# A change to a kernel

A Trainium2 kernel in raw Bass. Each change is traced through the code before it is run; then its result is given, and at the end why.

## The inputs

The reference program's inputs, by name, type and shape:

~~~text
x: float32 [12500, 256]
src: int32 [200000]
dst: int32 [200000]
edge_attr3_1x1: float32 [200000, 1, 1]
L0_gnn_W: float32 [256, 256]
L0_gnn_w_att_src: float32 [1, 4, 64]
L0_gnn_w_att_dst: float32 [1, 4, 64]
L0_ffn_router_w1: float32 [256, 128]
L0_ffn_router_b1: float32 [128]
L0_ffn_router_w2: float32 [128, 6]
L0_ffn_router_b2: float32 [6]
L0_ffn_expert_w1: float32 [6, 256, 256]
L0_ffn_expert_b1: float32 [6, 256]
L0_ffn_expert_w2: float32 [6, 256, 256]
L0_ffn_expert_b2: float32 [6, 256]
L0_ffn_expert_w3: float32 [6, 256, 256]
L0_ffn_expert_b3: float32 [6, 256]
~~~

## The kernel

This version passes the check below. Parts that the changes do not touch are left out, as marked.

~~~python
import numpy as np
import concourse.bass as bass
from concourse import mybir
from contextlib import ExitStack
F32 = mybir.dt.float32
BF16 = mybir.dt.bfloat16
I32 = mybir.dt.int32
U16 = mybir.dt.uint16
ALU = mybir.AluOpType
ACT = mybir.ActivationFunctionType
AX = mybir.AxisListType
P = 128
N, D = 12500, 256
HEADS, OUT = 4, 64
E = 200000
GT = 8
GE = GT * P
NG = -(-E // GE)
EP = NG * GE
NB = -(-N // P)
NBD = NB + 1
LASTROWS = N - (NB - 1) * P
NPAIR = NB // 2
ROW = D + HEADS
LINE = D + 2 * HEADS
# ... lines 26 to 31 stand in the diff
HI = CI // 2
NSLOT = NCH * CI
NW = NSLOT + 4
SUMS_AT = 0
LOOK_AT = SUMS_AT + 4 * NW
NODE_AT = LOOK_AT + 2 * NW
READY = NODE_AT + 2 * NW
NIT = NSLOT // HI
DUE = READY + NIT + 2
REL = DUE + NIT + 1
PLAN = REL + NG
HB = 7
NQ = NB // HB
ER = 98
EW = EP // ER
PAD_DST = 99999.0
PAD_16 = 60000.0
EPS = 1e-5
SLOPE = 0.2
SPREAD = 60.0
AR = 16
WAITING = 4
TINY = 1e-37
YW = D + 8
TILE = 2 * P
NT = NBD - 1 + NX - 1
BEYOND = 65536.0
RSQRT_BITS = float(0x5f3759df)
assert NG % RING == 0 and NQ * HB == NB and NQ % 2 == 0 and NCH * CI >= NI and EW == 2 * GE and NB % 2 == 0
def not_negative(engine, into, word):
    engine.reg_alu(into, word, 0, ALU.max)
def identity(nc, ident, done, count):
    nc.gpsimd.memset(ident[:, :], 0.0).then_inc(done, 1)
    nc.gpsimd.wait_ge(done, count + 1)
    nc.gpsimd.affine_select(out=ident[:, :], in_=ident[:, :], compare_op=ALU.not_equal, fill=1.0,
                            base=0, pattern=[[-1, P]], channel_multiplier=1).then_inc(done, 1)
class Steps:
    def __init__(self, engine, sem, base=0):
        self.engine, self.sem, self.base, self.n = engine, sem, base, 0
    def did(self, instruction):
        instruction.then_inc(self.sem, 1)
        self.n += 1
    def settle(self):
        self.engine.wait_ge(self.sem, self.base + self.n)
def layer_norm_steps(nc, st, raw, stats, mv, rs, normed, n, ln_asked, ln_given, nth, free=None):
    dve = nc.vector
    v, r, t = rs
    for i in range(n):
        st.did(dve.bn_stats(stats[:, i, :], raw[:, i, :]))
    st.settle()
    st.did(dve.memset(t[:, 0:n], 0.0))
    for i in range(n):
        st.did(dve.bn_aggr(mv[:, i, :], stats[:, i, :]))
    st.settle()
    dve.tensor_scalar(v[:, 0:n], mv[:, 0:n, 1], EPS, None, ALU.add).then_inc(ln_asked, 1)
    dve.wait_ge(ln_given, nth)
    st.did(dve.tensor_tensor(t[:, 0:n], r[:, 0:n], r[:, 0:n], ALU.mult))
    st.settle()
    st.did(dve.tensor_tensor(t[:, 0:n], t[:, 0:n], v[:, 0:n], ALU.mult))
    st.settle()
    st.did(dve.tensor_scalar(t[:, 0:n], t[:, 0:n], -0.5, 1.5, ALU.mult, ALU.add))
    st.settle()
    st.did(dve.tensor_tensor(t[:, 0:n], t[:, 0:n], r[:, 0:n], ALU.mult))
    if free is not None:
        dve.wait_ge(*free)
    st.settle()
    for i in range(n):
        st.did(dve.tensor_scalar(normed[:, i, :], raw[:, i, :], mv[:, i, 0:1], t[:, i:i + 1],
                                 ALU.subtract, ALU.mult))
def rsqrt_guess(nc, n, v, r, asked, given, between, nth):
    act = nc.scalar
    act.wait_ge(asked, nth)
    act.activation(r[:, 0:n], v[:, 0:n], ACT.Ln).then_inc(between, 1)
    act.wait_ge(between, nth)
    act.activation(r[:, 0:n], r[:, 0:n], ACT.Exp, scale=-0.5).then_inc(given, 1)
def sort_edges(nc, K, edges, sorted_edges):
    NT = EP // P
    with ExitStack() as ctx:
        sb = lambda n, s, d=F32: ctx.enter_context(nc.sbuf_tensor("so_" + n, s, d))
        rows, wide = sb("rows", [ER, 3, EW]), sb("wide", [ER, EW, 4])
# ... lines 112 to 139 left out
        def _(pool):
            unsorted = pool.value_load(K.unsorted[0:1, 0:1], min_val=0, max_val=1)
            with pool.If(unsorted > 0):
# ... lines 143 to 147 left out
                with pool.Fori(0, NT) as t:
                    pool.wait_ge(to_place, t + 1)
                    pool.sem_inc(made, 1)
                    nc.gpsimd.indirect_dma_start(sorted_edges, bass.IndirectOffsetOnAxis(ap=at_i[:, 0:1], axis=0),
# ... lines 152 to 212 left out
def exact_bounds(nc, K, table, sched):
    BIG = 3e38
    with ExitStack() as ctx:
        sb = lambda n, s, d=F32: ctx.enter_context(nc.sbuf_tensor("xb_" + n, s, d))
        rows, drow, idx = sb("rows", [P, GT, LINE]), sb("drow", [P, GE]), sb("idx", [P, GT], I32)
        off, masked = sb("off", [P, GE]), sb("masked", [P, HEADS * P])
        top, most = sb("top", [P, HEADS, GT]), sb("most", [P, HEADS])
        node_max, up = sb("node_max", [P, NBD, HEADS]), sb("up", [P, NBD, HEADS])
        ps = ctx.enter_context(nc.psum_tensor("xb_ps", [P, 512], F32))
        names = ("row_in", "idx_in", "idx_seen", "gathered", "steps", "spread", "masked_", "done")
        row_in, idx_in, idx_seen, gathered, steps, spread, maxed, done = [
# ... lines 224 to 229 left out
        def _(sp):
            far = sp.value_load(K.far_apart[0:1, 0:1], min_val=0, max_val=1)
            reg = sp.alloc_register("xb_sp_g")
            with sp.If(far > 0):
                sp.sem_inc(done, 1)
                with sp.Fori(0, NI) as k:
                    g = word(sp, reg, k, 0, NG - 1)
# ... lines 237 to 241 left out
        def _(pool):
            far = pool.value_load(K.far_apart[0:1, 0:1], min_val=0, max_val=1)
            reg = pool.alloc_register("xb_pool_g")
            with pool.If(far > 0):
                with pool.Fori(0, NI) as k:
                    g = word(pool, reg, k, 0, NG - 1)
                    pool.wait_ge(done, k + 1)
                    pool.sem_inc(idx_seen, 1)
                    nc.gpsimd.tensor_copy(idx[:, :], K.src_col[:, bass.ds(g, 1), :].rearrange("p a j -> p (a j)"))\
# ... lines 251 to 253 left out
                    for j in range(GT):
                        nc.gpsimd.indirect_dma_start(rows[:, j, :], None, table,
                                                     bass.IndirectOffsetOnAxis(ap=idx[:, j:j + 1], axis=0),
                                                     bounds_check=N - 1).then_inc(gathered, 16)
        @block.tensor
        def _(pe):
            far = pe.value_load(K.far_apart[0:1, 0:1], min_val=0, max_val=1)
            with pe.If(far > 0):
                with pe.Fori(0, NI) as k:
                    pe.wait_ge(gathered, 16 * GT * (k + 1))
                    for j in range(GT):
                        if j:
                            pe.wait_ge(maxed, k * GT + j)
# ... lines 267 to 271 left out
        def _(dve):
# ... lines 273 to 275 left out
            with dve.If(far > 0):
# ... lines 277 to 279 left out
                PER = 4 + 2 * GT
                with dve.Fori(0, NI) as k:
# ... lines 282 to 288 left out
                    for j in range(GT):
                        dve.wait_ge(spread, k * GT + j + 1)
# ... lines 291 to 309 left out
def edge_tables(nc, edges, K, sched):
    with ExitStack() as ctx:
# ... lines 312 to 322 left out
        item_cmp, group_cmp, pair_cmp = sb("icmp", [P, 320]), sb("gcmp", [P, NG]), sb("pcmp", [NPAIR, 2 * NCH])
# ... lines 324 to 326 left out
        rel = sb("rel", [1, NG])
        pairs = sb("pairs", [1, 2 * NCH])
# ... lines 329 to 361 left out
        def _(pe):
# ... lines 363 to 384 left out
            nc.tensor.matmul(psB[0:1, 0:NG], ones[0:NB, :], group_cmp[0:NB, :],
# ... lines 386 to 390 left out
            nc.tensor.matmul(psB[0:1, 0:2 * NCH], ones[0:NPAIR, :], pair_cmp[:, :],
                             start=True, stop=True).then_inc(summed, 1)
        @block.vector
        def _(dve):
# ... lines 395 to 409 left out
            for n in range(12):
                a, j0 = n // 4, 4 * (n % 4)
                dve.wait_ge(turned, n + 1)
                out = (K.src_col, K.dst_col, K.dist_col)[a]
                to = out.rearrange("p (q s) j -> p s j q", s=2)[:, j0 // GT, j0 % GT:j0 % GT + 4, :]
# ... lines 415 to 430 left out
            st.did(v.tensor_scalar(group_cmp[0:NB, :], kk[0:NB, 0:NG], first[0:NB, 0:1], None, ALU.is_ge))
# ... lines 432 to 438 left out
            st.did(v.tensor_scalar(flat_g[:, :], flat_g[:, :], 0.0, float(NG - 1), ALU.max, ALU.min))
# ... lines 440 to 445 left out
            st.did(v.scalar_tensor_tensor(rel[:, :], kk[0:1, 0:NG], 1.0, psB[0:1, 0:NG], ALU.add, ALU.add))
# ... lines 447 to 450 left out
            st.did(v.tensor_scalar(pair_cmp[:, :], kk[0:NPAIR, 0:2 * NCH], float(HI), float(HI - 1), ALU.mult, ALU.add))
# ... lines 452 to 456 left out
            st.did(v.tensor_copy(pairs[:, :], psB[0:1, 0:2 * NCH]))
# ... lines 458 to 469 left out
            st.did(v.tensor_copy(tab[:, READY + 1:READY + 2 * NCH], pairs[:, 0:2 * NCH - 1]))
            st.did(v.tensor_scalar(tab[:, DUE + 1:DUE + NIT], pairs[:, 0:NIT - 1], -float(WAITING), 0.0, ALU.add, ALU.max))
            st.did(v.tensor_copy(tab[:, REL + RING:REL + NG], rel[:, 0:NG - RING]))
# ... lines 473 to 476 left out
def lookup_table(nc, K):
    with ExitStack() as ctx:
# ... lines 479 to 484 left out
        steps, asked, turned = [ctx.enter_context(nc.semaphore("lt_" + n)) for n in ("steps", "asked", "turned")]
# ... lines 486 to 525 left out
def constants(nc, K, W, att_src, att_dst):
    with ExitStack() as ctx:
# ... lines 528 to 533 left out
        loaded, made, steps = [ctx.enter_context(nc.semaphore("c_" + n)) for n in names]
# ... lines 535 to 728 left out
                    nc.scalar.activation(K.scores[:, bass.ds(i, 1), :].rearrange("p a b -> p (a b)"),
                                         psF[k][:, D + HEADS:D + 3 * HEADS], ACT.Copy).then_inc(scored, 1)
            rsqrt = lambda q: rsqrt_guess(nc, HB, rs[0], rs[1], asked, given, between, q + 1)
            rsqrt(0)
            make_rows(0, 0, None)
            make_rows(1, 1, None)
            with act.Fori(1, LAST) as it:
                make_rows(2 * it, 0, it)
                make_rows(2 * it + 1, 1, it)
            make_rows(2 * LAST, 0, LAST)
            make_rows(2 * LAST + 1, 1, LAST, more=False)
        @block.tensor
        def _(pe):
            def multiply(q, h, first=0):
                def turn(u):
                    k = (h * HB + u) % 2
                    for c in range(2):
                        t = nc.tensor.transpose(psT[k][:, c * P:(c + 1) * P], xn[h][:, u, c * P:(c + 1) * P],
                                                K.ident[:, :])
                    t.then_inc(turned, 1)
                pe.wait_ge(normed, q + 1)
                turn(0)
                for u in range(HB):
                    i = q * HB + u
                    k = (h * HB + u) % 2
                    if u + 1 < HB:
                        turn(u + 1)
                    pe.wait_ge(copied, i + 1)
                    if u >= 2 or not first:
                        pe.wait_ge(row_made, i - 1)
                        pe.wait_ge(scored, i - 1)
                    for c in range(2):
                        m = nc.tensor.matmul(psF[k][:, 0:D + 3 * HEADS], xT[k][:, c * P:(c + 1) * P], K.wcat[:, c, :],
                                             start=(c == 0), stop=(c == 1))
                    m.then_inc(multiplied, 1)
            multiply(0, 0, first=1)
            multiply(1, 1)
            with pe.Fori(1, LAST) as it:
                multiply(2 * it, 0)
                multiply(2 * it + 1, 1)
            pe.wait_ge(e_compared, 1)
            nc.tensor.matmul(psN[0:1, 0:2], ones[:, :], some[:, :], start=True, stop=True).then_inc(e_counted, 1)
            multiply(2 * LAST, 0)
            multiply(2 * LAST + 1, 1)
def main_stage(nc, K, table, x, sched, ydram, w, out):
    rw1, rb1, rw2, rb2 = w[0:4]
    with ExitStack() as ctx:
        def sb(n, s, d=F32):
            return ctx.enter_context(nc.sbuf_tensor("m_" + n, s, d))
        def sem(n):
            return ctx.enter_context(nc.semaphore("m_" + n))
        rows = sb("rows", [P, RING, GT, LINE])
        drow = sb("drow", [P, RING, GE], U16)
        by_edge = [sb(f"by_edge{i}", [P, GT, P]) for i in range(3)]
        by_node = [sb(f"by_node{i}", [P, GE], BF16) for i in range(3)]
        apart = [sb(f"apart{i}", [P, GE], BF16) for i in range(3)]
        one = sb("one", [P, 1])
        z = [sb(f"z{i}", [P, GT, HEADS]) for i in range(3)]
        e_sum = [sb(f"e_sum{i}", [P, GT, 8]) for i in range(3)]
        e_both = [sb(f"e_both{i}", [P, GT, 8]) for i in range(3)]
        msg = [sb(f"msg{i}", [P, GT, ROW]) for i in range(3)]
        sums = sb("sums", [P, AR, ROW])
        r1, rb = sb("r1", [P, 2, RH]), sb("rb", [P, 1])
        r2 = sb("r2", [P, NX])
        none = sb("none", [P, 2])
        xb, x1 = [sb(n, [P, 2, D]) for n in ("xb", "x1")]
        y = sb("y", [P, 2, YW])
        den, stats, mv = sb("den", [P, 2, HEADS]), sb("stats", [P, 2, 6]), sb("mv", [P, 2, 2])
        var, inv, newton = [sb(n, [P, 2]) for n in ("var", "inv", "newton")]
        yT = sb("yT", [P, 2, 2 * P])
        rhT = sb("rhT", [P, 2 * P])
        plan = sb("plan", [1, PLAN], I32)
        less_base = sb("less_base", [P, NBD])
        look_parts = sb("look_parts", [P, NBD, 24], BF16)
        look_full = sb("look_full", [P, NBD, 8])
        look_rest = sb("look_rest", [P, NBD, 8])
        bank = lambda n: ctx.enter_context(nc.psum_tensor("m_" + n, [P, 512], F32))
        psA = [bank(f"A{i}") for i in range(3)]
        psE = [bank(f"E{i}") for i in range(3)]
        psT, psR = bank("T"), bank("R")
# ... lines 809 to 815 stand in the diff
        scored, exped, weighted = sem("scored"), sem("exped"), sem("weighted")
        summed, added = sem("summed"), sem("added")
        parts_added, both_added, relative = sem("parts_added"), sem("both_added"), sem("relative")
        z_kept, wd_made, slot_free = sem("z_kept"), sem("wd_made"), sem("slot_free")
        asked, given, between = sem("asked"), sem("given"), sem("between")
        plan_in, look_steps = sem("plan_in"), sem("look_steps")
        light_steps, apart_made, node_onehots = sem("light_steps"), sem("apart_made"), sem("node_onehots")
        weights_in, ready = sem("weights_in"), sem("ready")
        x_in, y_made, y_turned, y_copied = sem("x_in"), sem("y_made"), sem("y_turned"), sem("y_copied")
        rh_made, rh_copied, logits, lg_copied = sem("rh_made"), sem("rh_copied"), sem("logits"), sem("lg_copied")
        x1_stored, y_stored = sem("x1_stored"), sem("y_stored")
        block = ctx.enter_context(nc.Block("main"))
        @block.sync
        def _(sp):
            sp.dma_start(plan[:, :], sched).then_inc(plan_in, 16)
            def spread(at, i):
# ... lines 832 to 838 stand in the diff
            for i in range(RING):
                spread(i * GE, i)
            sp.dma_start(r1[:, :, :], rw1.rearrange("(c p) n -> p c n", p=P)).then_inc(weights_in, 16)
            sp.dma_start(r2[:, :], rw2).then_inc(weights_in, 16)
            sp.dma_start(rb[:, :], rb1.rearrange("(p a) -> p a", a=1)).then_inc(weights_in, 16)
            for i in range(RING - 1):
                announce(0, i)
            sp.wait_ge(plan_in, 16)
            regs = [sp.alloc_register(f"sp_rel{i}") for i in range(RING)]
            until = [sp.alloc_register(f"sp_until{i}") for i in range(RING)]
            with sp.Fori(1, NCH) as c:
                sp.load(regs, plan[0:1, bass.ds(c * RING + REL, RING)])
                for r, word in zip(until, regs):
                    not_negative(sp, r, word)
                rel = [sp.snap(r, min_val=1, max_val=NI + 1) for r in until]
                for i in range(RING):
                    at = sp.snap((c * RING + i) * GE)
                    sp.wait_ge(weighted, rel[i])
                    sp.sem_inc(slot_free, 1)
                    spread(at, i)
                    if i:
                        announce(c, i - 1)
                    else:
                        announce(c - 1, RING - 1)
            announce(NCH - 1, RING - 1)
        @block.gpsimd
# ... lines 865 to 881 stand in the diff
            HALF = GT // 2
            CASES = ((0, slice(0, GT)), (1, slice(HALF, GT)), (2, slice(0, HALF)))
            flat = lambda t: t.rearrange("p a n -> p (a n)")
            words = [[dve.alloc_register(f"dve_word{q}{i}") for i in range(4)] for q in range(3)]
            groups = [dve.alloc_register(f"dve_group{q}") for q in range(3)]
            done, ready_pairs, due_pairs, due_word = [dve.alloc_register("dve_" + n) for n in ("done", "ready", "due", "due_word")]
            def fetch(q, k):
                dve.load(words[q], plan[0:1, bass.ds(k * 4 + SUMS_AT, 4)])
                not_negative(dve, groups[q], words[q][1])
            def rows_of(q):
                group = dve.snap(groups[q], min_val=0, max_val=NG - 1)
                return group, rows[:, bass.ds(group % RING, 1), :, :].rearrange("p a j n -> p (a j) n")
            def number_in_block(q):
                block = dve.snap(words[q][2], min_val=0, max_val=NB)
                group = dve.snap(groups[q], min_val=0, max_val=NG - 1)
                v.tensor_scalar(in_block[q], K.dst_col[:, bass.ds(group, 1), :].rearrange("p a j -> p (a j)"),
                                less_base[:, bass.ds(block, 1)], None, ALU.add).then_inc(relative, 1)
            def edge_onehot(k, q):
                half = dve.snap(words[q][3], min_val=0, max_val=2)
                for case, tiles in CASES:
                    with dve.If(half == case):
                        n = tiles.stop - tiles.start
                        dve.wait_ge(relative, k + 1)
                        v.tensor_tensor(by_edge[q][:, tiles, :], in_block[q][:, tiles].unsqueeze(2).broadcast_to([P, n, P]),
                                        K.row[:, :].unsqueeze(1).broadcast_to([P, n, P]), ALU.is_equal)\
                         .then_inc(edge_onehots, 1)
            def add_parts(k, q):
                dve.wait_ge(looked_up, k + 1)
                v.tensor_reduce(e_sum[q][:, :, :], psE[q][:, 0:GT * 24].rearrange("p (j n c) -> p j c n", n=3, c=8),
                                AX.X, ALU.add).then_inc(parts_added, 1)
            def add_score(k, q):
                group, rws = rows_of(q)
                dve.wait_ge(group_ready, group + 1)
                dve.wait_ge(parts_added, k + 1)
                v.tensor_tensor(e_both[q][:, :, :], e_sum[q][:, :, :], rws[:, :, D:LINE], ALU.add).then_inc(both_added, 1)
            def larger_score(k, q):
                dve.wait_ge(both_added, k + 1)
                v.tensor_tensor(z[q][:, :, :], e_both[q][:, :, 0:HEADS], e_both[q][:, :, HEADS:8], ALU.max)\
                 .then_inc(scored, 1)
            def item(k, i):
                after = (i + 1) % 3
                add_parts(k + 1, after)
                add_score(k + 1, after)
                group, rws = rows_of(i)
                dve.wait_ge(exped, k + 1)
                v.tensor_tensor(wd[i], msg[i][:, :, D:ROW], flat(K.dist_col[:, bass.ds(group, 1), :])
                                .unsqueeze(2).broadcast_to([P, GT, HEADS]), ALU.mult).then_inc(wd_made, 1)
                larger_score(k + 1, after)
                half = dve.snap(words[i][3], min_val=0, max_val=2)
                for case, tiles in CASES:
                    with dve.If(half == case):
                        dve.wait_ge(wd_made, k + 1)
                        v.tensor_tensor(
                            msg[i][:, tiles, 0:D].rearrange("p j (h n) -> p j h n", h=HEADS),
                            rws[:, tiles, 0:D].rearrange("p j (h n) -> p j h n", h=HEADS),
                            wd[i][:, tiles, :].unsqueeze(3).broadcast_to([P, tiles.stop - tiles.start, HEADS, OUT]),
                            ALU.mult).then_inc(weighted, 1)
                before = dve.snap(words[i][0], min_val=0, max_val=NB)
                fetch((i + 2) % 3, k + 2)
                number_in_block(after)
                add_sums(k, before, after)
                edge_onehot(k + 1, after)
            def add_sums(k, before, q):
                dve.wait_ge(summed, k + 2)
                dve.wait_ge(added, k + 1)
                to = flat(sums[:, bass.ds(before % AR, 1), :])
                v.tensor_tensor(to, to, psA[q][:, 0:ROW], ALU.add).then_inc(added, 1)
            A_STEPS, L_STEPS = 11, 16
            def take_sums(pair, adds):
                st = Steps(dve, light_steps, pair * L_STEPS)
                both = sums[:, bass.ds((pair % (AR // 2)) * 2, 2), :]
                dve.wait_ge(added, adds)
                st.did(v.tensor_scalar(den[:, :, :], both[:, :, D:ROW], TINY, None, ALU.max))
                st.settle()
                st.did(v.reciprocal(den[:, :, :], den[:, :, :]))
                dve.wait_ge(x1_stored, 16 * (pair + 1))
                st.settle()
                for i in range(2):
                    st.did(v.tensor_tensor(
                        x1[:, i, :].rearrange("p (h n) -> p h n", h=HEADS),
# ... lines 962 to 1054 left out
        def _(act):
# ... lines 1056 to 1068 left out
            def onehot(k, i, early=False):
                g = act.snap(groups[i], min_val=0, max_val=NG - 1)
# ... lines 1071 to 1076 left out
                a.activation(apart[i][:, :], drow[:, bass.ds(g % RING, 1), :].rearrange("p a n -> p (a n)"), ACT.Abs,
# ... lines 1078 to 1180 left out
        def _(pe):
# ... lines 1182 to 1186 left out
            def look_up(k, i, b):
                pe.wait_ge(node_onehots, k + 1)
                for j in range(GT):
# ... lines 1190 to 1193 left out
            def sum_up(k, i, half):
                for case, tiles in ((0, range(GT)), (1, range(GT // 2, GT)), (2, range(GT // 2))):
# ... lines 1196 to 1285 left out
def experts(nc, K, ydram, w, out):
# ... lines 1287 to 1290 left out
    with ExitStack() as ctx:
        def sb(n, s, d=F32):
            return ctx.enter_context(nc.sbuf_tensor("x_" + n, s, d))
        def sem(n):
            return ctx.enter_context(nc.semaphore("x_" + n))
# ... lines 1296 to 1300 left out
        sel, before = sb("sel", [P, NB, NX], BF16), sb("before", [P, NB, NX], BF16)
# ... lines 1302 to 1314 left out
        YR, CR = 8, 3
# ... lines 1316 to 1322 left out
        loaded, made, steps, bias_in = sem("loaded"), sem("made"), sem("steps"), sem("bias_in")
        exp_asked, exp_given = sem("exp_asked"), sem("exp_given")
        sel_made, cnt_made, cntb_made, before_made, ranked = [
            sem(n) for n in ("sel_made", "cnt_made", "cntb_made", "before_made", "ranked")]
        gates_made, gates_stored = sem("gates_made"), sem("gates_stored")
        low_ready, low_by_pool, low_by_act, low_by_dve, low_apart, high_made, mapped, slots_made = [
            sem(n) for n in ("low_ready", "low_by_pool", "low_by_act", "low_by_dve", "low_apart", "high_made", "mapped",
                             "slots_made")]
        gathered = [sem(f"gathered{i}") for i in range(YR)]
        scattered, turned, y_copied = sem("scattered"), sem("turned"), sem("y_copied")
        l1_done, l2_done, l3_done = sem("l1_done"), sem("l2_done"), sem("l3_done")
        h1_made, h2_made, biased, weighed, con_made = [sem(n) for n in ("h1_made", "h2_made", "biased", "weighed", "con_made")]
        c1_made, c2_made, c3_made = sem("c1_made"), sem("c2_made"), sem("c3_made")
# ... lines 1336 to 1357 left out
        def _(pool):
# ... lines 1359 to 1371 left out
            def gather(t):
                for i in range(2):
                    g.indirect_dma_start(yr[t % YR][:, i, :], None, ydram,
                                         bass.IndirectOffsetOnAxis(ap=from_i[:, 2 * t + i:2 * t + i + 1], axis=0))\
                     .then_inc(gathered[t % YR], 16)
            def scatter(t):
# ... lines 1378 to 1380 left out
                for i in range(2):
                    g.indirect_dma_start(out, bass.IndirectOffsetOnAxis(ap=to_i[:, 2 * t + i:2 * t + i + 1], axis=0),
# ... lines 1383 to 1603 left out
        def _(pe):
# ... lines 1605 to 1621 left out
            def turn(t):
                pe.wait_ge(gathered[t % YR], 32 * (t // YR + 1))
# ... lines 1624 to 1662 left out
def gnn_ffn_kernel(nc, x, src, dst, dist, W, att_src, att_dst, *rest):
    *w, out = rest
    K = Kept()
# ... lines 1666 to 1670 left out
    K.edges = edges
    K.dst_row = nc.dram_tensor("dst_row", [EP], U16).ap()
    with ExitStack() as ctx:
        sb = lambda n, s, d=F32: ctx.enter_context(nc.sbuf_tensor(n, s, d))
        K.ident, K.row = sb("ident", [P, P]), sb("row", [P, P])
        K.nid, K.base = sb("nid", [P, NBD]), sb("base", [P, NBD])
        K.far_apart, K.unsorted = sb("far_apart", [1, 1], I32), sb("unsorted", [1, 1], I32)
        K.look = sb("look", [P, NBD, 2 * HEADS])
        K.src_col = sb("src_col", [P, NG, GT], I32)
        K.lg = sb("lg", [P, NB, NX])
        K.dst_col, K.dist_col = sb("dst_col", [P, NG, GT]), sb("dist_col", [P, NG, GT])
# ... lines 1682 to 1711 left out
~~~

## The check

Each version is built for the chip and then run in the instruction-level simulator with its race detector on. The run must end, and the outputs must be finite and agree with the reference within bounds. A version can fail by a data race, a semaphore race, a deadlock, NaN or inf, wrong values, a read of memory that it has not written, or a refusal by the build. The simulator fills memory that was never written with NaN and refuses most reads of bytes that still belong to an earlier tile.

## Change 1, to the kernel above

~~~diff
--- before.py
+++ after.py
@@ -26,6 +26,7 @@
 NX = 6
 RH = 128
 RING = 4
+LANES = 4
 NCH = NG // RING
 CI = 6
 NI = NG + NB - 1
@@ -809,7 +810,7 @@
         ps_logits = psR[:, 320:336].rearrange("p (i n) -> p i n", n=8)
         wd = [a[:, 320:320 + GT * HEADS].rearrange("p (j h) -> p j h", h=HEADS) for a in psA]
         in_block = [a[:, 384:384 + GT] for a in psA]
-        gathered = [sem(f"gathered{i}") for i in range(RING)]
+        landed = [sem(f"landed{k}") for k in range(LANES)]
         spread_row = [sem(f"spread_row{i}") for i in range(RING)]
         gathers_seen = sem("gathers_seen")
         group_ready, edge_onehots, looked_up = sem("group_ready"), sem("edge_onehots"), sem("looked_up")
@@ -832,7 +833,8 @@
                 sp.dma_start(drow[:, i, :], K.dst_row[bass.ds(at, GE)].partition_broadcast(P))\
                   .then_inc(spread_row[i], 16)
             def announce(c, i):
-                sp.wait_ge(gathered[i], 16 * GT * (c + 1))
+                for k in range(LANES):
+                    sp.wait_ge(landed[k], 16 * (GT // LANES) * (c * RING + i + 1))
                 sp.sem_inc(gathers_seen, 1)
                 sp.wait_ge(spread_row[i], 16 * (c + 1))
                 sp.sem_inc(group_ready, 1)
@@ -865,17 +867,18 @@
         def _(pool):
             def gather(g):
                 for j in range(GT):
+                    n = g * GT + j
+                    if n >= LANES:
+                        pool.wait_ge(landed[n % LANES], 16 * (n // LANES))
                     nc.gpsimd.indirect_dma_start(
                         rows[:, g % RING, j, :], None, table,
-                        bass.IndirectOffsetOnAxis(ap=K.src_col[:, g, j:j + 1], axis=0)).then_inc(gathered[g % RING], 16)
+                        bass.IndirectOffsetOnAxis(ap=K.src_col[:, g, j:j + 1], axis=0)).then_inc(landed[n % LANES], 16)
             for g in range(NG):
                 if g >= RING:
                     pool.wait_ge(slot_free, g - RING + 1)
-                if g:
-                    pool.wait_ge(gathered[(g - 1) % RING], 16 * GT * ((g - 1) // RING + 1))
                 gather(g)
-            for i in range(RING):
-                pool.wait_ge(gathered[i], 16 * GT * NCH)
+            for k in range(LANES):
+                pool.wait_ge(landed[k], 16 * GT * NG // LANES)
         @block.vector
         def _(dve):
             v = nc.vector
~~~

### Trace

1. The hunks in order.
- Hunk 1 adds `LANES = 4`.
- Hunk 2 replaces the four `gathered[i]` semaphores in `main_stage` with four `landed[k]`. The total stays the same.
- Hunk 3 changes `announce(c, i)` on SP. One wait on `gathered[i]` becomes four waits on `landed[0..3]` at 16 * (GT // LANES) * (c * RING + i + 1).
- Hunk 4 changes the Pool queue. Gather n = g * GT + j increments `landed[n % 4]` and first waits there for 16 * (n // 4). The per-group wait on the previous group is removed, and the final waits are rewritten.
- No buffer, shape, bank or DMA access pattern changes.

2. Constants. GE = 8 * 128 = 1024, and NG = ceil(200000 / 1024) = 196. RING = 4, so NCH = 49 and NG % RING is 0. GT // LANES = 2 exactly, and 8 is a multiple of 4, so each group puts exactly two gathers on each lane: j = 0 and 4 on lane 0, 1 and 5 on lane 1, 2 and 6 on lane 2, 3 and 7 on lane 3.

3. Pool, first trips. For g = 0, n = 0..3 are issued with no wait on semaphores at 0. At n = 4, lane 0 is awaited at 16, which only gather 0 can supply. At n = 7, lane 3 is awaited at 16. For g = 1, n = 8 waits for lane 0 at 32, that is gathers 0 and 4 complete, and n = 12 waits for 48. At g = 100, j = 0, n = 800: the wait is 16 * 200 = 3200, the full increments of the 200 earlier gathers on lane 0. The last gather, n = 1567, is on lane 3 and waits for 16 * 391 = 6256.

4. Can partial increments of two gathers on one lane make up a false 16? The Trainium skill's DMA page warns of exactly this for two DMAs in flight that share a semaphore, and asks for one semaphore per in-flight slot. Here the queue executes `pool.wait_ge(landed[n % LANES], 16 * (n // LANES))` before each issue, so a lane never has two gathers in flight. Different lanes may finish in any order, but they count on different semaphores. The question is closed by that line.

5. SP's targets. `announce(0, 0)` waits for 32 on every lane, which means gathers 0 to 7: both of group 0's on each lane. `announce(0, 2)` waits for 96, the end of group 2. In the loop at c = 1, i = 0, `announce(0, 3)` gives 32 * 4 = 128, the end of group 3. At c = 1, i = 1, `announce(1, 0)` gives 32 * 5 = 160, group 4. At c = 25, i = 3, `announce(25, 2)` gives 32 * 103 = 3296, group 102. The last, `announce(48, 3)`, gives 32 * 196 = 6272. The target always covers all of group g and nothing beyond it.

6. Can SP's wait be met by later gathers while one of its group is missing? The third gather of a lane is issued only after Pool has seen 32 there, so a value of at least 32 implies the first two have landed; likewise at each later multiple. Later gathers may push the count past SP's target before SP looks, which a greater-or-equal wait tolerates. Nothing in the printed code clears `landed`, so the order still holds.

7. Removed wait. The line on `gathered[(g - 1) % RING]` had ordered the whole of group g - 1 before group g. Without it, gather 8 can start while 5, 6 and 7 are in flight. They write slots `rows[:, 0, 5..7, :]` and `rows[:, 1, 0, :]`, which are disjoint. The index reads use separate columns of `K.src_col`, already complete before this stage in the unchanged code, and the gathers only read `table`. At most four gathers are in flight, against eight before, so pressure on descriptor rings does not rise.

8. Slot reuse. Group 4 writes `rows[:, 0]` again. For write after write, gather 32 waits on lane 0 for 128, which includes gather 0; same j means n differs by 32, hence the same lane. For readers, `pool.wait_ge(slot_free, g - RING + 1)` remains: g = 4 needs 1, given at c = 1, i = 0 after `sp.wait_ge(weighted, rel[0])`. Group 195 needs 192, and SP makes 48 * 4 = 192 increments. The reader guard is intact.

9. Readers of gathered rows. `add_score` waits `group_ready` at group + 1. SP increments that after all four lane waits and after `spread_row[i]`, in program order on SP. Every one of the eight gathers is therefore behind the increment. The later `item` read through `rws` follows through `exped` and the same group. Left-out lines in ACT and PE are not seen; the diff does not alter them.

10. Can the new waits form a cycle? Pool waits on its own earlier gathers, which complete without help, and on `slot_free`. For g = 4 it needs SP to have passed `announce(0, 0..2)`, requiring groups 0 to 2, and `weighted` at rel[0]. Group 3 is announced only after slot_free reaches 1, but this order of SP is unchanged and Pool issues group 3 without any `slot_free` wait. In the middle, at c = 25, i = 1, SP waits for group 100 (3232 on each lane); Pool needed slot_free 97 for it, given at c = 25, i = 0, since 24 * 4 + 1 = 97. The awaited gathers are always already released. No cycle appears.

11. Build matters. Four waits in a row on SP: `multiply` on PE likewise places `copied`, `row_made` and `scored` waits one after another with loop-derived values, and each is a separate instruction. The target is affine in `c`, as `(c * RING + i) * GE` already is. Its four per-i values differ where the old target was shared, a small register demand. The maximum 6272 equals the old 16 * 8 * 49 = 6272, so the value range does not grow.

12. Tail. `16 * GT * NG // LANES` is 25088 // 4 = 6272 on each of four lanes, equal to 392 gathers per lane. Nothing is left in flight and nothing unreachable is awaited.

13. Weighing. The riskiest new access is a gather of group g + 1 started while group g is still landing, with lane counts shared across groups. It is closed by the per-lane wait before every issue, together with SP's wait on all four lanes. The remaining doubt is how a detector treats an SP wait whose semaphore has run ahead, and registers on SP. The forecast is a pass.

Verdict before the run: it passes the check (chance of passing: 88 in 100).

### Result

The version passed the check. It also gave the right result on a Trainium2 chip.

## Why change 1 passed

A near version failed with a semaphore race:

~~~text
SemaphoreRace: Pool (I-2427) waits for semaphore $160 m_gathered0 >= 96, which can be met by Pool (I-2403) (incremented it to 16), Pool (I-2406) (incremented it to 32), Pool (I-2409) (incremented it to 48), Pool (I-2412) (incremented it to 64), Pool (I-2415) (incremented it to 80), Pool (I-2418) (incremented it to 96) and also by Pool (I-2409) (incremented it to 48), Pool (I-2412) (incremented it to 64), Pool (I-2415) (incremented it to 80), Pool (I-2418) (incremented it to 96), Pool (I-2421) (incremented it to 112), Pool (I-2424) (incremented it to 128): on hardware the wait may pass after either.
~~~

From that version to this one:

~~~diff
--- before.py
+++ after.py
@@ -27,4 +27,5 @@
 RH = 128
 RING = 4
+LANES = 4
 NCH = NG // RING
 CI = 6
@@ -810,5 +811,5 @@
         wd = [a[:, 320:320 + GT * HEADS].rearrange("p (j h) -> p j h", h=HEADS) for a in psA]
         in_block = [a[:, 384:384 + GT] for a in psA]
-        gathered = [sem(f"gathered{i}") for i in range(RING)]
+        landed = [sem(f"landed{k}") for k in range(LANES)]
         spread_row = [sem(f"spread_row{i}") for i in range(RING)]
         gathers_seen = sem("gathers_seen")
@@ -833,5 +834,6 @@
                   .then_inc(spread_row[i], 16)
             def announce(c, i):
-                sp.wait_ge(gathered[i], 16 * GT * (c + 1))
+                for k in range(LANES):
+                    sp.wait_ge(landed[k], 16 * (GT // LANES) * (c * RING + i + 1))
                 sp.sem_inc(gathers_seen, 1)
                 sp.wait_ge(spread_row[i], 16 * (c + 1))
@@ -864,18 +866,18 @@
         @block.gpsimd
         def _(pool):
-            UNDERWAY = 2
             def gather(g):
                 for j in range(GT):
+                    n = g * GT + j
+                    if n >= LANES:
+                        pool.wait_ge(landed[n % LANES], 16 * (n // LANES))
                     nc.gpsimd.indirect_dma_start(
                         rows[:, g % RING, j, :], None, table,
-                        bass.IndirectOffsetOnAxis(ap=K.src_col[:, g, j:j + 1], axis=0)).then_inc(gathered[g % RING], 16)
+                        bass.IndirectOffsetOnAxis(ap=K.src_col[:, g, j:j + 1], axis=0)).then_inc(landed[n % LANES], 16)
             for g in range(NG):
                 if g >= RING:
                     pool.wait_ge(slot_free, g - RING + 1)
-                if g:
-                    pool.wait_ge(gathered[(g - 1) % RING], 16 * (GT * ((g - 1) // RING + 1) - UNDERWAY))
                 gather(g)
-            for i in range(RING):
-                pool.wait_ge(gathered[i], 16 * GT * NCH)
+            for k in range(LANES):
+                pool.wait_ge(landed[k], 16 * GT * NG // LANES)
         @block.vector
         def _(dve):
~~~

The riskiest point is that four semaphores now count 1568 gathers, with group g + 1 starting while group g may still be landing. `pool.wait_ge(landed[n % LANES], 16 * (n // LANES))` stands before every gather from n = 4 on. It asks for the full count of all earlier gathers on that lane, so each lane has at most one in flight. Each Pool wait can be met only by the complete set: 16 at n = 4, 32 at n = 8, 6256 at n = 1567. SP's `16 * (GT // LANES) * (c * RING + i + 1)` is two whole gathers per group on each lane, and the third gather on a lane is issued only after 32.

The near version put all eight gathers of a group on one semaphore and waited for `16 * (GT * ((g - 1) // RING + 1) - UNDERWAY)`, which is 96 of 128 at g = 1. The message says that I-2403 to I-2418 can meet it, and also I-2409 to I-2424. So 96 does not say which gathers landed. That rule comes from the message; the DMA skill page agrees, since DMAs finish independently and it asks for one semaphore per in-flight slot. The kernel before change 1 also shared a semaphore among eight, but waited for all 128. SP's full wait stood in the near version too, so wrong data there is not shown (not run on the chip).

The trace in hindsight. The forecast was right. Step 4 decided it: one gather in flight per lane, ordered by the wait before each issue; step 6 carried this over to SP's targets. The result settles the doubts of step 13: the detector accepts SP waits whose semaphore may have run ahead, and the build accepts the extra SP waits. Step 7's claim that `K.src_col` was complete beforehand, and the later ordering through `exped` in step 9, rested partly on left-out lines.

To carry over. When several indirect DMAs in flight share a semaphore, check whether each increment that a wait does not count is ordered after the wait or after the increments that it counts. If one is ordered after neither, the wait does not tell which have landed, while one semaphore per lane with a full wait before each reuse does.
